# Two-layer attention and mixture-of-experts kernel: ordering of the softmax-sum scratch on the Vector engine, the DRAM view for attention-output stores, and the load waits of the two expert phases

A Trainium2 kernel in raw Bass, reviewed for correctness before it was run.

## The reference

~~~python
import numpy as np
import jax
import jax.numpy as jnp
def _softmax(x, axis=-1):
    return jax.nn.softmax(x, axis=axis)
def _gelu(x):
    return jax.nn.gelu(x, approximate=True)
def _silu(x):
    return jax.nn.silu(x)
def _sigmoid(x):
    return jax.nn.sigmoid(x)
def _layernorm(x, axis=-1, eps=1e-05):
    m = jnp.mean(x, axis=axis, keepdims=True)
    v = jnp.var(x, axis=axis, keepdims=True)
    return (x - m) / jnp.sqrt(v + eps)
def _scatter_add(tgt, idx, src, axis=0):
    return tgt.at[idx].add(src)
def _segment_sum(src, seg, n):
    return jax.ops.segment_sum(src, seg, n)
kernel_name = 'mk_prb_d2_jaxref_r8_de883c'
def setup_inputs(seed: int=0):
    np.random.seed(seed)
    _w = jnp.asarray
    def _L0_attn_setup():
        import jax, jax.numpy as jnp
        import numpy as np
        DM = 128
        NH = 16
        key = jax.random.key(seed)
        ks = jax.random.split(key, 9)
        B, S = (8, 128)
        sc = 1.0 / np.sqrt(DM)
        return {'x': jax.random.normal(ks[0], (B, S, DM), jnp.float32), 'Wq': jax.random.normal(ks[1], (DM, DM), jnp.float32) * sc, 'bq': jax.random.normal(ks[2], (DM,), jnp.float32) * 0.02, 'Wk': jax.random.normal(ks[3], (DM, DM), jnp.float32) * sc, 'bk': jax.random.normal(ks[4], (DM,), jnp.float32) * 0.02, 'Wv': jax.random.normal(ks[5], (DM, DM), jnp.float32) * sc, 'bv': jax.random.normal(ks[6], (DM,), jnp.float32) * 0.02, 'Wo': jax.random.normal(ks[7], (DM, DM), jnp.float32) * sc, 'bo': jax.random.normal(ks[8], (DM,), jnp.float32) * 0.02}
    _L0_attn_in = _L0_attn_setup()
    def _L0_ffn_setup():
        import jax, jax.numpy as jnp
        import numpy as np
        B, S, D, H, E = (4, 256, 128, 512, 8)
        key = jax.random.key(seed)
        ks = jax.random.split(key, 8)
        s_d = 1.0 / np.sqrt(D)
        s_h = 1.0 / np.sqrt(H)
        return {'x': jax.random.normal(ks[0], (B, S, D), dtype=jnp.float32), 'gate_w': jax.random.uniform(ks[1], (E, D), jnp.float32, -s_d, s_d), 'gate_b': jax.random.uniform(ks[2], (E,), jnp.float32, -s_d, s_d), 'w1': jax.random.uniform(ks[3], (E, H, D), jnp.float32, -s_d, s_d), 'b1': jax.random.uniform(ks[4], (E, H), jnp.float32, -s_d, s_d), 'w2': jax.random.uniform(ks[5], (E, D, H), jnp.float32, -s_h, s_h), 'b2': jax.random.uniform(ks[6], (E, D), jnp.float32, -s_h, s_h)}
    _L0_ffn_in = _L0_ffn_setup()
    def _L1_attn_setup():
        import jax, jax.numpy as jnp
        import numpy as np
        N_EMBD = 128
        BLOCK_SIZE = 256
        ATTN_SPAN = 32
        LN_EPS = 1e-05
        def _band_mask(T, span, dtype):
            ones = jnp.ones((T, T), dtype=dtype)
            return jnp.tril(ones, 0) * (1.0 - jnp.tril(ones, -span))
        def _layer_norm(h, w, b):
            mu = jnp.mean(h, axis=-1, keepdims=True)
            var = jnp.var(h, axis=-1, keepdims=True)
            return (h - mu) * jax.lax.rsqrt(var + LN_EPS) * w + b
        key = jax.random.key(seed)
        k_x, k_w, k_b, k_lw = jax.random.split(key, 4)
        B, T, C = (4, BLOCK_SIZE, N_EMBD)
        x = jax.random.normal(k_x, (B, T, C), dtype=jnp.float32)
        lim = 1.0 / np.sqrt(C)
        W_qkv = jax.random.uniform(k_w, (C, 3 * C), minval=-lim, maxval=lim, dtype=jnp.float32)
        b_qkv = jax.random.uniform(k_b, (3 * C,), minval=-lim, maxval=lim, dtype=jnp.float32)
        ln_w = jnp.ones((C,), dtype=jnp.float32)
        ln_b = jnp.zeros((C,), dtype=jnp.float32)
        return {'x': x, 'W_qkv': W_qkv, 'b_qkv': b_qkv, 'ln_w': ln_w, 'ln_b': ln_b}
    _L1_attn_in = _L1_attn_setup()
    def _L1_ffn_setup():
        import jax, jax.numpy as jnp
        import numpy as np
        D_MODEL = 128
        N_EXPERTS = 8
        TOP_K = 2
        HIDDEN = 4 * D_MODEL
        key = jax.random.key(seed)
        ks = jax.random.split(key, 6)
        B, S = (2, 256)
        x = jax.random.normal(ks[0], (B, S, D_MODEL), dtype=jnp.float32)
        shared_w1 = jax.random.normal(ks[1], (HIDDEN, D_MODEL), dtype=jnp.float32) * 0.02
        shared_w2 = jax.random.normal(ks[2], (D_MODEL, HIDDEN), dtype=jnp.float32) * 0.02
        experts_w1 = jax.random.normal(ks[3], (N_EXPERTS, HIDDEN, D_MODEL), dtype=jnp.float32) * 0.02
        experts_w2 = jax.random.normal(ks[4], (N_EXPERTS, D_MODEL, HIDDEN), dtype=jnp.float32) * 0.02
        gate_w = jax.random.normal(ks[5], (N_EXPERTS, D_MODEL), dtype=jnp.float32) * 0.02
        return {'x': x, 'shared_w1': shared_w1, 'shared_w2': shared_w2, 'experts_w1': experts_w1, 'experts_w2': experts_w2, 'gate_w': gate_w}
    _L1_ffn_in = _L1_ffn_setup()
    _d = {'L0_attn_x': _L0_attn_in['x'], 'L0_attn_Wq': _L0_attn_in['Wq'], 'L0_attn_bq': _L0_attn_in['bq'], 'L0_attn_Wk': _L0_attn_in['Wk'], 'L0_attn_bk': _L0_attn_in['bk'], 'L0_attn_Wv': _L0_attn_in['Wv'], 'L0_attn_bv': _L0_attn_in['bv'], 'L0_attn_Wo': _L0_attn_in['Wo'], 'L0_attn_bo': _L0_attn_in['bo'], 'L0_ffn_gate_w': _L0_ffn_in['gate_w'], 'L0_ffn_gate_b': _L0_ffn_in['gate_b'], 'L0_ffn_w1': _L0_ffn_in['w1'], 'L0_ffn_b1': _L0_ffn_in['b1'], 'L0_ffn_w2': _L0_ffn_in['w2'], 'L0_ffn_b2': _L0_ffn_in['b2'], 'L1_attn_W_qkv': _L1_attn_in['W_qkv'], 'L1_attn_b_qkv': _L1_attn_in['b_qkv'], 'L1_attn_ln_w': _L1_attn_in['ln_w'], 'L1_attn_ln_b': _L1_attn_in['ln_b'], 'L1_ffn_shared_w1': _L1_ffn_in['shared_w1'], 'L1_ffn_shared_w2': _L1_ffn_in['shared_w2'], 'L1_ffn_experts_w1': _L1_ffn_in['experts_w1'], 'L1_ffn_experts_w2': _L1_ffn_in['experts_w2'], 'L1_ffn_gate_w': _L1_ffn_in['gate_w']}
    _x0 = _d['L0_attn_x']
    _d['L0_attn_x'] = jax.random.normal(jax.random.fold_in(jax.random.key(seed), 1), (32, 256, 128), dtype=_x0.dtype)
    del _x0
    return _d
def reference(L0_attn_x, L0_attn_Wq, L0_attn_bq, L0_attn_Wk, L0_attn_bk, L0_attn_Wv, L0_attn_bv, L0_attn_Wo, L0_attn_bo, L0_ffn_gate_w, L0_ffn_gate_b, L0_ffn_w1, L0_ffn_b1, L0_ffn_w2, L0_ffn_b2, L1_attn_W_qkv, L1_attn_b_qkv, L1_attn_ln_w, L1_attn_ln_b, L1_ffn_shared_w1, L1_ffn_shared_w2, L1_ffn_experts_w1, L1_ffn_experts_w2, L1_ffn_gate_w):
    def _L0_attn_ref(x, Wq, bq, Wk, bk, Wv, bv, Wo, bo):
        import jax, jax.numpy as jnp
        import numpy as np
        DM = 128
        NH = 16
        B, S, dm = x.shape
        H = NH
        dk = dm // H
        Q = (x @ Wq.T + bq).reshape(B, S, H, dk)
        K = (x @ Wk.T + bk).reshape(B, S, H, dk)
        V = (x @ Wv.T + bv).reshape(B, S, H, dk)
        scores = jnp.einsum('bqhd,bkhd->hbqk', Q, K)
        attn = jax.nn.softmax(scores, axis=1)
        heads = jnp.einsum('hbqk,bkhd->bqhd', attn, V).reshape(B, S, dm)
        return heads @ Wo.T + bo
    def _L0_ffn_ref(x, gate_w, gate_b, w1, b1, w2, b2):
        import jax, jax.numpy as jnp
        import numpy as np
        B, S, D, H, E = (4, 256, 128, 512, 8)
        b, s, d = x.shape
        xf = x.reshape(-1, d)
        logits = xf @ gate_w.T + gate_b
        top1 = jnp.argmax(logits, axis=-1)
        out = jnp.zeros_like(xf)
        n_experts = w1.shape[0]
        for e in range(n_experts):
            h = jax.nn.relu(xf @ w1[e].T + b1[e])
            y = h @ w2[e].T + b2[e]
            out = out + jnp.where((top1 == e)[:, None], y, jnp.zeros((), y.dtype))
        return out.reshape(b, s, d)
    def _L1_attn_ref(x, W_qkv, b_qkv, ln_w, ln_b):
        import jax, jax.numpy as jnp
        import numpy as np
        N_EMBD = 128
        BLOCK_SIZE = 256
        ATTN_SPAN = 32
        LN_EPS = 1e-05
        def _band_mask(T, span, dtype):
            ones = jnp.ones((T, T), dtype=dtype)
            return jnp.tril(ones, 0) * (1.0 - jnp.tril(ones, -span))
        def _layer_norm(h, w, b):
            mu = jnp.mean(h, axis=-1, keepdims=True)
            var = jnp.var(h, axis=-1, keepdims=True)
            return (h - mu) * jax.lax.rsqrt(var + LN_EPS) * w + b
        B, T, C = x.shape
        qkv = x @ W_qkv + b_qkv
        q, k, v = jnp.split(qkv, 3, axis=-1)
        scale = np.sqrt(C * ATTN_SPAN).astype(np.float32)
        scores = jnp.einsum('bid,bjd->bij', q, k) / scale
        scores = scores * _band_mask(T, ATTN_SPAN, x.dtype)[None, :, :]
        out = jnp.einsum('bij,bjd->bid', scores, v)
        return _layer_norm(out, ln_w, ln_b)
    def _L1_ffn_ref(x, shared_w1, shared_w2, experts_w1, experts_w2, gate_w):
        import jax, jax.numpy as jnp
        import numpy as np
        D_MODEL = 128
        N_EXPERTS = 8
        TOP_K = 2
        HIDDEN = 4 * D_MODEL
        B, S, D = x.shape
        T = B * S
        x_flat = x.reshape(T, D)
        shared = jnp.einsum('td,dh->th', x_flat, shared_w1.T)
        shared = jnp.einsum('th,hd->td', jax.nn.silu(shared), shared_w2.T)
        gate_logits = x_flat @ gate_w.T
        top_k_gates, top_k_idx = jax.lax.top_k(gate_logits, TOP_K)
        top_k_gates = jax.nn.softmax(top_k_gates, axis=1)
        gates = jnp.zeros((T, N_EXPERTS), dtype=x.dtype)
        gates = gates.at[jnp.arange(T)[:, None], top_k_idx].set(top_k_gates)
        h = jnp.einsum('td,ehd->teh', x_flat, experts_w1)
        expert_out = jnp.einsum('teh,edh->ted', jax.nn.silu(h), experts_w2)
        selected = jnp.einsum('ted,te->td', expert_out, gates)
        return (shared + selected).reshape(B, S, D)
    x = L0_attn_x
    xn = _layernorm(x, axis=-1)
    x = x + _L0_attn_ref(xn, L0_attn_Wq, L0_attn_bq, L0_attn_Wk, L0_attn_bk, L0_attn_Wv, L0_attn_bv, L0_attn_Wo, L0_attn_bo) + _L0_ffn_ref(xn, L0_ffn_gate_w, L0_ffn_gate_b, L0_ffn_w1, L0_ffn_b1, L0_ffn_w2, L0_ffn_b2)
    xn = _layernorm(x, axis=-1)
    x = x + _L1_attn_ref(xn, L1_attn_W_qkv, L1_attn_b_qkv, L1_attn_ln_w, L1_attn_ln_b) + _L1_ffn_ref(xn, L1_ffn_shared_w1, L1_ffn_shared_w2, L1_ffn_experts_w1, L1_ffn_experts_w2, L1_ffn_gate_w)
    return x
_drawn_inputs = setup_inputs
def setup_inputs(seed=0):
    import zlib
    import numpy as np
    out = dict(_drawn_inputs(seed))
    spreads = {'L1_attn_ln_w': (1.0, 0.2), 'L1_attn_ln_b': (0.0, 0.1)}
    factors = {'L0_attn_bo': 5.743,
     'L0_ffn_b1': 6.29,
     'L0_ffn_b2': 5.04,
     'L1_ffn_shared_w1': 3.068,
     'L1_ffn_shared_w2': 3.024,
     'L1_ffn_experts_w1': 4.308,
     'L1_ffn_experts_w2': 4.284,
     'L1_ffn_gate_w': 5.008}
    for name, (base, spread) in spreads.items():
        noise = np.random.default_rng([zlib.crc32(name.encode()), seed]).standard_normal(out[name].shape)
        drawn = base * np.exp(spread * noise) if base else spread * noise
        out[name] = jnp.asarray(drawn.astype(out[name].dtype))
    for name, factor in factors.items():
        out[name] = (out[name] * factor).astype(out[name].dtype)
    return out
~~~

## The kernel before

This version failed with a data race:

~~~text
RaceCondition: Single-core race (core 0)
WRITE(Z) without proper synchronization with prior op READ(Z) which is DVE instruction #1026, but this WRITE is only synchronized with DVE instructions through #1025.
Prior Instruction I-5337 : DVE Reciprocal wait:S[b_norm]>=61 out=[dt.float32@R_set:[[256, 128], [1, 128]]] in=[dt.float32@Z_set:[[128, 128], [1, 128]]]  update:S[b_r]++1
Current Instruction I-5339 : DVE TensorReduce wait:S[b_exp]>=256 out=[dt.float32@Z_set:[[128, 128], [1, 128]]] in=[dt.float32@Ex_set+12288:[[16384, 128], [1, 128], [128, 32]]] op=AluOpType.add axis=AxisListType.X  update:S[b_sum]++1
~~~

Parts that the change does not touch are left out, as marked.

~~~python
import concourse.bass as bass
from concourse import mybir
from contextlib import ExitStack
F32 = mybir.dt.float32
BF16 = mybir.dt.bfloat16
ALU = mybir.AluOpType
ACT = mybir.ActivationFunctionType
AX = mybir.AxisListType
P = 128
B, S, D = 32, 256, 128
T = B * S
TT = 512
NT = T // TT
SUB = TT // P
NS = T // P
H = 16
DK = D // H
E = 8
HID = 512
HC = HID // P
EPS = 1e-5
SPAN = 32
SCALE1 = 1.0 / float((D * SPAN) ** 0.5)
NPART = 3
KROWS = NPART * NPART * DK
BG = 4
NBG = B // BG
PRIO_NONE = -3.0e38
# ... lines 29 to 36 left out
def is_last(t, n):
    return isinstance(t, int) and t == n - 1
def started(t, k):
    return not isinstance(t, int) or t >= k
def chain(eng, sem, base):
    state = [0]
# ... lines 43 to 58 left out
NORM_LINKS = 8
def layer_kernel(nc, x, Wq, bq, Wk, bk, Wv, bv, Wo, bo, gate0_w, gate0_b, w1_0, b1_0, w2_0, b2_0,
# ... lines 61 to 63 left out
    xnT_d = nc.dram_tensor("xnT_d", [P, T], F32).ap()
    qs_d = nc.dram_tensor("qs_d", [NPART, D, T], BF16).ap()
    ks_d = nc.dram_tensor("ks_d", [NPART, D, T], BF16).ap()
    oT_d = nc.dram_tensor("oT_d", [D, T], F32).ap()
    x1_d = nc.dram_tensor("x1_d", [P, NS, D], F32).ap()
    xn1T_d = nc.dram_tensor("xn1T_d", [P, T], F32).ap()
    ctx = ExitStack()
    with ctx:
        def sb(name, shape, dt=F32, c=ctx):
            return c.enter_context(nc.sbuf_tensor(name, shape, dt))
        def pb(name, shape, c, dt=F32):
            return c.enter_context(nc.psum_tensor(name, shape, dt))
        def sem(name):
            return ctx.enter_context(nc.semaphore(name))
# ... lines 78 to 88 left out
        V = sb("V", [P, NS, D])
        G0 = sb("G0", [P, NS, E])
        G1 = sb("G1", [P, NS, E])
        with ExitStack() as ph:
# ... lines 93 to 131 left out
            WLOADS = 10
            block = ph.enter_context(nc.Block())
            @block.sync
            def _(sp):
# ... lines 136 to 143 left out
                def body(t, s):
                    if started(t, 2):
                        sp.wait_ge(a_xn, t - 1)
                    sp.dma_start(xt[:, s, :, :], x_v[:, bass.ds(t * SUB, SUB), :]).then_inc(a_x[s], 16)
                sweep(sp, NT, body)
            @block.gpsimd
            def _(pool):
# ... lines 151 to 164 left out
                def body(t, s):
                    if not is_last(t, NT):
                        norm(t + 1, 1 - s)
                    for n in range(2):
# ... lines 169 to 180 left out
            def _(dve):
# ... lines 182 to 198 left out
                def body(t, s):
                    if not is_last(t, NT):
                        norm(t + 1, 1 - s, (8 * (t + 1 - (1 - s)) + 16))
                    for n in range(2):
# ... lines 203 to 205 left out
                    dve.wait_ge(a_v, t + 1)
                    dve.tensor_tensor(V[:, bass.ds(t * SUB, SUB), :], pV[:],
                                      bv_bc[:].unsqueeze(1).broadcast_to([P, SUB, D]), ALU.add)
                    dve.tensor_tensor(G0[:, bass.ds(t * SUB, SUB), :], pL[:],
                                      gb_bc[:].unsqueeze(1).broadcast_to([P, SUB, E]), ALU.add)\
                       .then_inc(a_vs, 1)
# ... lines 212 to 214 left out
            def _(pe):
# ... lines 216 to 231 left out
                def body(t, s):
                    if not is_last(t, NT):
                        transpose(t + 1, 1 - s)
                    pe.wait_ge(a_xT, t + 1)
# ... lines 236 to 250 left out
            def _(act):
                def copy_x(t, s):
# ... lines 253 to 257 left out
                    act.wait_ge(a_xT, t + 1)
                    act.dma_start(xnT_d[:, bass.ds(t * TT, TT)], xnT[:, s, :]).then_inc(a_xTd[s], 16)
                act.wait_ge(a_w, 16 * WLOADS)
                def body(t, s):
                    if not is_last(t, NT):
                        copy_x(t + 1, 1 - s)
                    if started(t, 1):
                        act.wait_ge(a_low, 2 * t)
                        act.wait_ge(a_mid, 2 * t)
                    if started(t, 2):
                        act.wait_ge(a_pd[s], 16 * (t - s))
                    for n, (ps, bias) in enumerate(((pQ, bqc), (pK, bkc))):
                        act.wait_ge(a_q, 2 * t + n + 1)
                        act.activation(qf[:, n, :], ps[:], ACT.Identity, bias=bias[:]).then_inc(a_qf, 1)
                        act.activation(parts[:, s, n, 0, :], ps[:], ACT.Identity, bias=bias[:])\
                           .then_inc(a_qf, 1)
                    for n, dst in enumerate((qs_d, ks_d)):
                        act.wait_ge(a_low, 2 * t + n + 1)
                        act.wait_ge(a_mid, 2 * t + n + 1)
                        act.dma_start(dst[:, :, bass.ds(t * TT, TT)].rearrange("a d t -> d a t"),
                                      parts[:, s, n, :, :]).then_inc(a_pd[s], 16)
                copy_x(0, 0)
                sweep(act, NT, body)
                for s in range(2):
                    act.wait_ge(a_pd[s], 16 * NT)
                    act.wait_ge(a_xTd[s], 8 * NT)
        with ExitStack() as ph:
            qk = sb("qk", [KROWS, 2, 2, T], BF16, ph)
            Ex = sb("Ex", [P, 4, B, P], F32, ph)
            Vh = sb("Vh", [P, 2, NS, DK], F32, ph)
            mg = sb("mg", [P, P, NBG], F32, ph)
            negm = sb("negm", [P, P], F32, ph)
            mh = sb("mh", [P, 2, P], BF16, ph)
            ml = sb("ml", [P, 2, P], BF16, ph)
            Z = sb("Z", [P, P], F32, ph)
            R = sb("R", [P, 2, P], F32, ph)
            Oev = sb("Oev", [P, 2, NBG, P], F32, ph)
            pA = pb("pA", [P, 2, BG, P], ph)
            pB = pb("pB", [P, 2, 2, BG, P], ph)
            pO = pb("pO", [P, NBG, P], ph)
            b_qk = [sem("b_qk0"), sem("b_qk1")]
            b_z = sem("b_z")
            b_s1 = sem("b_s1")
            b_red = sem("b_red")
            b_nm = sem("b_nm")
            b_mh = sem("b_mh")
            b_m = sem("b_m")
            b_s2 = sem("b_s2")
            b_exp = sem("b_exp")
            b_sum = sem("b_sum")
            b_r = sem("b_r")
            b_norm = sem("b_norm")
            b_vh = sem("b_vh")
            b_pv = sem("b_pv")
            b_oev = sem("b_oev")
            b_od = [sem("b_od0"), sem("b_od1")]
            LOADS = 12 * 16
            oT_v = oT_d.rearrange("d (g c h q) -> d g c h q", g=NBG, c=BG, h=2)
            block = ph.enter_context(nc.Block())
            @block.sync
            def _(sp):
                def load(h, s):
                    for i in range(NPART):
                        for j in range(NPART):
                            r = (NPART * i + j) * DK
                            sp.dma_start(qk[r:r + DK, s, 0, :], qs_d[i, bass.ds(h * DK, DK), :])\
                              .then_inc(b_qk[s], 16)
                    for i in range(NPART):
                        r = NPART * i * DK
                        sp.dma_start(qk[r:r + NPART * DK, s, 1, :],
                                     ks_d[:, bass.ds(h * DK, DK), :]).then_inc(b_qk[s], 16)
                def store(h, w, qh):
                    sp.wait_ge(b_oev, w + 1)
                    for c in range(BG):
                        sp.dma_start(oT_v[bass.ds(h * DK, DK), :, c, qh, :],
                                     Oev[32 * c:32 * c + DK, qh, :, :]).then_inc(b_od[qh], 16)
                def body(h, s):
                    if started(h, 1):
                        sp.wait_ge(b_s2, 16 * h)
                    if not is_last(h, H):
                        load(h + 1, 1 - s)
                    if started(h, 1):
                        store(h - 1, 2 * h - 1, 1)
                    store(h, 2 * h, 0)
                load(0, 0)
                sweep(sp, H, body)
                store(H - 1, 2 * H - 1, 1)
                for qh in range(2):
                    sp.wait_ge(b_od[qh], 16 * BG * H)
            @block.tensor
            def _(pe):
                def s1_group(n, head_slot, qh, kc, g):
                    if not isinstance(n, int) or n >= 2:
                        pe.wait_ge(b_red, n - 1)
                    for c in range(BG):
                        tok = (BG * g + c) * S
                        ins = nc.tensor.matmul(pA[:, g % 2, c, :],
                                               qk[:, head_slot, 1, tok + kc * P:tok + kc * P + P],
                                               qk[:, head_slot, 0, tok + qh * P:tok + qh * P + P],
                                               start=True, stop=True)
                    ins.then_inc(b_s1, 1)
                def s2_group(n, u, s, j, g):
                    qh, kc = j // 2, j % 2
                    if not isinstance(n, int) or n >= 2:
                        pe.wait_ge(b_exp, n - 1)
                    for k in range(2):
                        for i, m in enumerate((mh, ml)):
                            nc.tensor.matmul(pB[:, g % 2, k, :, :], identb[:],
                                             m[:, j % 2, :].unsqueeze(1).broadcast_to([P, BG, P]),
                                             start=(i == 0), stop=False, skip_group_check=True)
                        for c in range(BG):
                            tok = (2 * BG * g + BG * k + c) * S
                            ins = nc.tensor.matmul(pB[:, g % 2, k, c, :],
                                                   qk[:, s, 1, tok + kc * P:tok + kc * P + P],
                                                   qk[:, s, 0, tok + qh * P:tok + qh * P + P],
                                                   start=False, stop=(c == BG - 1), skip_group_check=True)
                    ins.then_inc(b_s2, 1)
                def pv_group(v, s, j, g):
                    kc = j % 2
                    for k in range(2):
                        for c in range(BG):
                            b = 2 * BG * g + BG * k + c
                            ins = nc.tensor.matmul(pO[32 * c:32 * c + DK, b // BG, :],
                                                   Vh[:, s, 2 * b + kc, :], Ex[:, j, b, :],
                                                   start=(kc == 0 and (b // BG) % 4 == 0), stop=(kc == 1),
                                                   skip_group_check=True)
                    if g == 3:
                        ins.then_inc(b_pv, 1)
                def pv_waits(v, h, j):
                    pe.wait_ge(b_norm, v + 1)
                    if j == 0:
                        pe.wait_ge(b_vh, h + 1)
                    if j % 2 == 0:
                        if not isinstance(h, int) or 2 * h + j // 2 > 0:
                            pe.wait_ge(b_oev, 2 * h + j // 2)
                def body(h, s):
                    for j in range(4):
                        u = 4 * h + j
                        first_pv = started(h, 1) or j >= 2
                        lag_j, lag_s = (j - 2, s) if j >= 2 else (j + 2, 1 - s)
                        for g in range(NBG):
                            if j < 3:
                                s1_group(8 * (u + 1) + g, s, (j + 1) // 2, (j + 1) % 2, g)
                            elif not is_last(h, H):
                                if g == 0:
                                    pe.wait_ge(b_qk[1 - s], (h + 1 - (1 - s)) * (LOADS // 2) + LOADS)
                                s1_group(8 * (u + 1) + g, 1 - s, 0, 0, g)
                            if g % 2 == 1:
                                if g == 1:
                                    pe.wait_ge(b_m, u + 1)
                                s2_group(4 * u + g // 2, u, s, j, g // 2)
                                if first_pv:
                                    if g == 1:
                                        pv_waits(u - 2, h if j >= 2 else h - 1, lag_j)
                                    pv_group(u - 2, lag_s, lag_j, g // 2)
                pe.wait_ge(b_z, 1)
                pe.wait_ge(b_qk[0], LOADS)
                for g in range(NBG):
                    s1_group(g, 0, 0, 0, g)
                sweep(pe, H, body)
                for j in (2, 3):
                    pv_waits(4 * (H - 1) + j, H - 1, j)
                    for g in range(4):
                        pv_group(4 * (H - 1) + j, 1, j, g)
            @block.vector
            def _(dve):
                def maxima(u, m):
                    for g in range(NBG):
                        dve.wait_ge(b_s1, 8 * u + g + 1)
                        dve.tensor_reduce(mg[:, :, g], pA[:, g % 2, :, :].rearrange("p b q -> p q b"),
                                          AX.X, ALU.max).then_inc(b_red, 1)
                    dve.wait_ge(b_red, 8 * u + 8)
                    if not isinstance(u, int) or u >= 1:
                        dve.wait_ge(b_m, u)
                    dve.tensor_reduce(negm[:], mg[:], AX.X, ALU.max, negate=True).then_inc(b_nm, 1)
                    dve.wait_ge(b_nm, u + 1)
                    if not isinstance(u, int) or u >= 2:
                        dve.wait_ge(b_s2, 4 * (u - 1))
                    dve.tensor_copy(mh[:, m, :], negm[:]).then_inc(b_mh, 1)
                    dve.wait_ge(b_mh, u + 1)
                    dve.tensor_tensor(ml[:, m, :], negm[:], mh[:, m, :], ALU.subtract).then_inc(b_m, 1)
                def sums(u, j):
                    dve.wait_ge(b_exp, 4 * u + 4)
                    dve.tensor_reduce(Z[:], Ex[:, j, :, :].rearrange("p b q -> p q b"), AX.X, ALU.add)\
                       .then_inc(b_sum, 1)
                    dve.wait_ge(b_sum, u + 1)
                    if not isinstance(u, int) or u >= 2:
                        dve.wait_ge(b_norm, u - 1)
                    dve.reciprocal(R[:, j % 2, :], Z[:]).then_inc(b_r, 1)
                def body(h, s):
                    for j in range(4):
                        u = 4 * h + j
                        if not (is_last(h, H) and j == 3):
                            maxima(u + 1, (j + 1) % 2)
                        sums(u, j)
                dve.memset(pO[:], 0.0).then_inc(b_z, 1)
                maxima(0, 0)
                sweep(dve, H, body)
            @block.scalar
            def _(act):
                def evac(h, qh):
                    w = 2 * h + qh
                    act.wait_ge(b_pv, 2 * w + 2)
                    if started(h, 1):
                        act.wait_ge(b_od[qh], 16 * BG * h)
                    act.copy(Oev[:, qh, :, :], pO[:]).then_inc(b_oev, 1)
                def body(h, s):
                    if started(h, 2):
                        act.wait_ge(b_pv, 4 * (h - 1))
                    act.copy(Vh[:, s, :, :], V[:, :, bass.ds(h * DK, DK)]).then_inc(b_vh, 1)
                    for j in range(4):
                        u = 4 * h + j
                        if started(h, 1):
                            act.wait_ge(b_pv, u - 3)
                        for g in range(4):
                            act.wait_ge(b_s2, 4 * u + g + 1)
                            act.activation(Ex[:, j, 2 * BG * g:2 * BG * (g + 1), :],
                                           pB[:, g % 2, :, :, :].rearrange("p k b q -> p (k b) q"),
                                           ACT.Exp).then_inc(b_exp, 1)
                        if j == 1 and started(h, 1):
                            evac(h - 1, 1)
                        if j == 3:
                            evac(h, 0)
                sweep(act, H, body)
                evac(H - 1, 1)
            @block.gpsimd
            def _(pool):
                def body(h, s):
                    for j in range(4):
                        u = 4 * h + j
                        pool.wait_ge(b_r, u + 1)
                        pool.tensor_tensor(Ex[:, j, :, :], Ex[:, j, :, :],
                                           R[:, j % 2, :].unsqueeze(1).broadcast_to([P, B, P]),
                                           ALU.mult).then_inc(b_norm, 1)
# ... lines 492 to 503 left out
        with ExitStack() as ph:
# ... lines 505 to 520 left out
            NW = 2 * E + 1
            SMALL = 9
# ... lines 523 to 562 left out
            def _(act):
                def one(k, s, w1, w2, e):
                    act.wait_ge(c_tr, k + 1)
                    act.copy(w1T[:, bass.ds(k, 1), :], p1[:, s, :].unsqueeze(1)).then_inc(c_ev1, 1)
                act.wait_ge(c_b1, 1)
                act.copy(b1T[:].rearrange("p e c -> p (e c)"), pb1[:])
                groups(act, one)
            @block.vector
            def _(dve):
                def one(k, s, w1, w2, e):
                    dve.wait_ge(c_tr, k + 1)
                    dve.tensor_copy(w2T[:, bass.ds(k, 1), :, :], p2[:, s, :, :].unsqueeze(1)).then_inc(c_ev2, 1)
                groups(dve, one)
                link = chain(dve, c_g, 0)
# ... lines 577 to 584 left out
                link(pool.memset(mdiag[:], 1.0))
                link(pool.memset(mcross[:], 1.0))
                link(pool.affine_select(out=mdiag[:], in_=mdiag[:], compare_op=ALU.is_ge, fill=0.0, base=0,
                                        pattern=[[1, P]], channel_multiplier=-1))
                link(pool.affine_select(out=mdiag[:], in_=mdiag[:], compare_op=ALU.is_ge, fill=0.0,
                                        base=SPAN - 1, pattern=[[-1, P]], channel_multiplier=1))
                link(pool.affine_select(out=mcross[:], in_=mcross[:], compare_op=ALU.is_ge, fill=0.0,
                                        base=SPAN - 1 - P, pattern=[[-1, P]], channel_multiplier=1))
        with ExitStack() as ph:
            xnT = sb("d_xnT", [P, 2, TT], F32, ph)
            oT = sb("d_oT", [P, 2, TT], F32, ph)
            acc = sb("d_acc", [P, 2, SUB, D], F32, ph)
            gt = sb("d_gt", [P, 2, SUB, E], F32, ph)
            gT = sb("d_gT", [E + 1, 2, TT], F32, ph)
            hT = sb("d_hT", [P, 2, HC, TT], F32, ph)
            st = sb("d_st", [P, SUB, 6], F32, ph)
            mean = sb("d_mean", [P, SUB], F32, ph)
            tmp = sb("d_tmp", [P, SUB], F32, ph)
            rs = sb("d_rs", [P, SUB], F32, ph)
            xn = sb("d_xn", [P, SUB, D], F32, ph)
            xn1T = sb("d_xn1T", [P, TT], F32, ph)
            pH = pb("d_pH", [P, HC, TT], ph)
            pY = pb("d_pY", [P, 2, SUB, D], ph)
            pC = pb("d_pC", [P, SUB, D], ph)
            pL = pb("d_pL", [P, SUB, E], ph)
            d_x = [sem("d_x0"), sem("d_x1")]
            d_ones = sem("d_ones")
            d_gt = sem("d_gt")
            d_gTp = sem("d_gTp")
            d_gT = sem("d_gT")
            d_c = sem("d_c")
            d_up = sem("d_up")
            d_h = sem("d_h")
            d_y = sem("d_y")
            d_acc = sem("d_acc")
            d_ln = sem("d_ln")
            d_ve = sem("d_ve")
            d_rs = sem("d_rs")
            d_xn = sem("d_xn")
            d_tr = sem("d_tr")
            d_xT = sem("d_xT")
            d_lg = sem("d_lg")
            d_lgs = sem("d_lgs")
            d_x1d = [sem("d_x1d0"), sem("d_x1d1")]
            d_xTd = sem("d_xTd")
            TPT = 1 + E
            block = ph.enter_context(nc.Block())
            @block.sync
            def _(sp):
                def body(t, s):
                    if started(t, 2):
                        sp.wait_ge(d_y, E * (t - 1))
                        sp.wait_ge(d_x1d[s], 8 * (t - s))
                        sp.wait_ge(d_xn, t - 1)
                    sp.dma_start(xnT[:, s, :], xnT_d[:, bass.ds(t * TT, TT)]).then_inc(d_x[s], 16)
                    sp.dma_start(oT[:, s, :], oT_d[:, bass.ds(t * TT, TT)]).then_inc(d_x[s], 16)
                    sp.dma_start(acc[:, s, :, :], x_v[:, bass.ds(t * SUB, SUB), :]).then_inc(d_x[s], 16)
                sweep(sp, NT, body)
            @block.tensor
            def _(pe):
                def up(t, s, e):
                    if e == 0:
                        pe.wait_ge(d_x[s], 24 * (t - s) + 48)
                    for c in range(HC):
                        if started(t, 1) or e > 0:
                            pe.wait_ge(d_h, HC * (E * t + e - 1) + c + 1)
                        nc.tensor.matmul(pH[:, c, :], w1T[:, e, c * P:(c + 1) * P], xnT[:, s, :],
                                         start=True, stop=True).then_inc(d_up, 1)
                def down(t, s, e):
                    n = E * t + e
                    pe.wait_ge(d_h, HC * (n + 1))
                    if started(t, 1) or e >= 2:
                        pe.wait_ge(d_acc, TPT * t + e - (0 if e >= 2 else 1))
                    for j in range(SUB):
                        for c in range(HC):
                            ins = nc.tensor.matmul(pY[:, e % 2, j, :], hT[:, e % 2, c, j * P:(j + 1) * P],
                                                   w2T[:, e, c, :], start=(c == 0), stop=(c == HC - 1))
                    ins.then_inc(d_y, 1)
                def choice(t, s):
                    pe.wait_ge(d_gt, t + 1)
                    if started(t, 1):
                        pe.wait_ge(d_xT, t)
                    for j in range(SUB):
                        ins = nc.tensor.transpose(pC[0:E, j, :], gt[:, s, j, :], ident[:])
                    ins.then_inc(d_gTp, 1)
                def project(t, s):
                    pe.wait_ge(d_gT, t + 1)
                    for j in range(SUB):
                        nc.tensor.matmul(pC[:, j, :], oT[:, s, j * P:(j + 1) * P], wT[:, 3, :],
                                         start=True, stop=False)
                        ins = nc.tensor.matmul(pC[:, j, :], gT[:, s, j * P:(j + 1) * P], b2x[:],
                                               start=False, stop=True)
                    ins.then_inc(d_c, 1)
                def next_norm(t, s):
                    pe.wait_ge(d_xn, t + 1)
                    for j in range(SUB):
                        ins = nc.tensor.transpose(pC[:, j, :], xn[:, j, :], ident[:])
                    ins.then_inc(d_tr, 1)
                def next_logits(t):
                    pe.wait_ge(d_xT, t + 1)
                    if started(t, 1):
                        pe.wait_ge(d_lgs, t)
                    for j in range(SUB):
                        ins = nc.tensor.matmul(pL[:, j, :], xn1T[:, j * P:(j + 1) * P], g1T[:],
                                               start=True, stop=True)
                    ins.then_inc(d_lg, 1)
                def body(t, s):
                    for e in range(E):
                        if e < E - 1:
                            up(t, s, e + 1)
                        elif not is_last(t, NT):
                            up(t + 1, 1 - s, 0)
                        if started(t, 1) and e == 1:
# ... lines 698 to 711 left out
            def _(act):
                def body(t, s):
                    for e in range(E):
                        n = E * t + e
                        if started(t, 1) or e >= 2:
                            act.wait_ge(d_y, n - 1)
                        for c in range(HC):
# ... lines 719 to 727 left out
                def copy_xn(t):
# ... lines 729 to 733 left out
                    act.wait_ge(d_xT, t + 1)
                    act.dma_start(xn1T_d[:, bass.ds(t * TT, TT)], xn1T[:]).then_inc(d_xTd, 16)
                act.wait_ge(d_ones, 1)
                sweep(act, NT, body)
# ... lines 738 to 740 left out
            def _(dve):
# ... lines 742 to 754 left out
                def logits(t):
                    dve.wait_ge(d_lg, t + 1)
                    dve.tensor_copy(G1[:, bass.ds(t * SUB, SUB), :], pL[:]).then_inc(d_lgs, 1)
                def body(t, s):
                    if started(t, 2):
                        dve.wait_ge(d_y, E * (t - 1))
                    dve.tensor_copy(gt[:, s, :, :], G0[:, bass.ds(t * SUB, SUB), :]).then_inc(d_gt, 1)
                    dve.wait_ge(d_gt, t + 1)
                    dve.wait_ge(d_x[s], 24 * (t - s) + 48)
# ... lines 764 to 789 left out
            def _(pool):
                def body(t, s):
                    pool.wait_ge(d_acc, TPT * (t + 1))
                    pool.dma_start(x1_d[:, bass.ds(t * SUB, SUB), :], acc[:, s, :, :]).then_inc(d_x1d[s], 16)
                    pool.wait_ge(d_ln, t + 1)
                    norm_factors(pool, chain(pool, d_ve, NORM_LINKS * t), st[:], mean[:], rs[:], tmp[:],
                                 *(c[:] for c in norm_c)).then_inc(d_rs, 1)
                sweep(pool, NT, body)
                for s in range(2):
                    pool.wait_ge(d_x1d[s], 8 * NT)
        with ExitStack() as ph:
            m1 = sb("g_m1", [P, NS], F32, ph)
# ... lines 802 to 826 left out
                dve.wait_ge(g_e, 1)
                link(dve.tensor_scalar(c1[:], m2[:], 1.0, None, ALU.add))
                link(dve.reciprocal(m1[:], c1[:]))
                link(dve.tensor_tensor(m2[:], m2[:], m1[:], ALU.mult))
                link(dve.tensor_tensor(oh1[:], oh1[:], bc(m1), ALU.mult))
                link(dve.tensor_tensor(oh2[:], oh2[:], bc(m2), ALU.mult))
                link(dve.tensor_tensor(G1[:], oh1[:], oh2[:], ALU.add))
            @block.scalar
            def _(act):
                act.wait_ge(g_d, 1)
                act.activation(m2[:], m2[:], ACT.Exp).then_inc(g_e, 1)
        with ExitStack() as ph:
            xnT = sb("f_xnT", [P, 2, TT], F32, ph)
            acc = sb("f_acc", [P, 2, SUB, D], F32, ph)
            qkT = sb("f_qkT", [P, 2, TT], F32, ph)
            v = sb("f_v", [P, SUB, D], F32, ph)
            sm = sb("f_sm", [P, 2, 3, P], F32, ph)
            o = sb("f_o", [P, SUB, D], F32, ph)
            hT = sb("f_hT", [P, 2, HC, TT], F32, ph)
            st = sb("f_st", [P, SUB, 6], F32, ph)
            mean = sb("f_mean", [P, SUB], F32, ph)
            tmp = sb("f_tmp", [P, SUB], F32, ph)
            rs = sb("f_rs", [P, SUB], F32, ph)
            pH = pb("f_pH", [P, HC, TT], ph)
            pY = pb("f_pY", [P, 2, SUB, D], ph)
            pM = pb("f_pM", [P, 2, TT], ph)
            NE = E + 1
            f_x = [sem("f_x0"), sem("f_x1")]
            f_up = sem("f_up")
            f_h = sem("f_h")
            f_y = sem("f_y")
            f_acc = sem("f_acc")
            f_qk = sem("f_qk")
            f_qks = sem("f_qks")
            f_v = sem("f_v")
            f_vs = sem("f_vs")
            f_s = sem("f_s")
            f_sm = sem("f_sm")
            f_o = sem("f_o")
            f_os = sem("f_os")
            f_ln = sem("f_ln")
            f_ve = sem("f_ve")
            f_rs = sem("f_rs")
            f_out = [sem("f_out0"), sem("f_out1")]
            TPT = NE + 1
            weight = [2 * E] + list(range(E, 2 * E))
            block = ph.enter_context(nc.Block())
            @block.sync
            def _(sp):
                def body(t, s):
                    if started(t, 2):
                        sp.wait_ge(f_y, NE * (t - 1))
                        sp.wait_ge(f_out[s], 8 * (t - s))
                    sp.dma_start(xnT[:, s, :], xn1T_d[:, bass.ds(t * TT, TT)]).then_inc(f_x[s], 16)
                    sp.dma_start(acc[:, s, :, :], x1_d[:, bass.ds(t * SUB, SUB), :]).then_inc(f_x[s], 16)
                sweep(sp, NT, body)
            @block.tensor
            def _(pe):
                def up(t, s, e):
                    k = (s + e) % 2
                    if e == 0:
                        pe.wait_ge(f_x[s], 16 * (t - s) + 32)
                    for c in range(HC):
                        if started(t, 1) or e > 0:
                            pe.wait_ge(f_h, HC * (NE * t + e - 1) + c + 1)
                        nc.tensor.matmul(pH[:, c, :], w1T[:, weight[e], c * P:(c + 1) * P], xnT[:, s, :],
                                         start=True, stop=True).then_inc(f_up, 1)
                def down(t, s, e):
                    k = (s + e) % 2
                    pe.wait_ge(f_h, HC * (NE * t + e + 1))
                    if started(t, 1) or e >= 2:
                        pe.wait_ge(f_acc, TPT * t + e - (1 if e >= 2 else 2))
                    for j in range(SUB):
                        for c in range(HC):
                            ins = nc.tensor.matmul(pY[:, k, j, :], hT[:, k, c, j * P:(j + 1) * P],
                                                   w2T[:, weight[e], c, :], start=(c == 0), stop=(c == HC - 1))
                    ins.then_inc(f_y, 1)
                def project_qk(t, s):
                    if started(t, 1):
                        pe.wait_ge(f_os, t)
                    for n in range(2):
                        nc.tensor.matmul(pM[:, n, :], wqkv[:, n * D:(n + 1) * D], xnT[:, s, :],
                                         start=True, stop=True).then_inc(f_qk, 1)
                def project_v(t, s):
                    pe.wait_ge(f_qks, 2 * t + 1)
                    for j in range(SUB):
                        ins = nc.tensor.matmul(pM[:, 0, j * P:(j + 1) * P], xnT[:, s, j * P:(j + 1) * P],
                                               wqkv[:, 2 * D:3 * D], start=True, stop=True)
                    ins.then_inc(f_v, 1)
                def scores(t, b):
                    pe.wait_ge(f_qks, 2 * t + 2)
                    if b == 0:
                        pe.wait_ge(f_vs, t + 1)
                    for n, (key, query) in enumerate(((0, 0), (1, 1), (0, 1))):
                        ins = nc.tensor.matmul(pM[:, b, n * P:(n + 1) * P],
                                               qkT[:, 1, (2 * b + key) * P:(2 * b + key + 1) * P],
                                               qkT[:, 0, (2 * b + query) * P:(2 * b + query + 1) * P],
                                               start=True, stop=True)
                    ins.then_inc(f_s, 1)
                def attend(t):
                    pe.wait_ge(f_sm, 4 * t + 4)
                    for b in range(2):
                        nc.tensor.matmul(pM[:, 0, 2 * b * P:(2 * b + 1) * P], sm[:, b, 0, :],
                                         v[:, 2 * b, :], start=True, stop=True)
                        nc.tensor.matmul(pM[:, 0, (2 * b + 1) * P:(2 * b + 2) * P], sm[:, b, 1, :],
# ... lines 932 to 935 left out
                def body(t, s):
                    for e in range(NE):
                        if e < NE - 1:
                            up(t, s, e + 1)
                        elif not is_last(t, NT):
                            up(t + 1, 1 - s, 0)
                        if e == 1:
# ... lines 943 to 954 left out
            def _(act):
                def body(t, s):
                    for e in range(NE):
                        n = NE * t + e
                        k = (s + e) % 2
                        if started(t, 1) or e >= 2:
                            act.wait_ge(f_y, n - 1)
                        for c in range(HC):
                            act.wait_ge(f_up, HC * n + c + 1)
# ... lines 964 to 973 left out
            def _(dve):
                def add_expert(t, s, e):
                    k = (s + e) % 2
                    dve.wait_ge(f_y, NE * t + e + 1)
                    if e:
                        dve.wait_ge(f_acc, TPT * t + e)
# ... lines 980 to 986 left out
                def body(t, s):
                    dve.wait_ge(f_x[s], 16 * (t - s) + 32)
                    dve.tensor_copy(gt[:], G1[:, bass.ds(t * SUB, SUB), :]).then_inc(f_gt, 1)
                    dve.wait_ge(f_gt, t + 1)
                    link = chain(dve, f_ln, t * LINKS)
                    for e in range(NE):
                        add_expert(t, s, e)
                        if e == 1:
# ... lines 995 to 1016 left out
                        if e == 7:
# ... lines 1018 to 1024 left out
                            link(dve.tensor_tensor(o[:], o[:], lnb[:].unsqueeze(1).broadcast_to([P, SUB, D]),
                                                   ALU.add))
                    dve.wait_ge(f_acc, TPT * t + NE)
                    dve.tensor_tensor(acc[:, s, :, :], acc[:, s, :, :], o[:], ALU.add).then_inc(f_acc, 1)
                LINKS = 4
# ... lines 1030 to 1033 left out
            def _(pool):
                def body(t, s):
# ... lines 1036 to 1038 left out
                    pool.wait_ge(f_acc, TPT * (t + 1))
                    pool.dma_start(out_v[:, bass.ds(t * SUB, SUB), :], acc[:, s, :, :]).then_inc(f_out[s], 16)
                sweep(pool, NT, body)
                for s in range(2):
                    pool.wait_ge(f_out[s], 8 * NT)
_INS = ['L0_attn_x', 'L0_attn_Wq', 'L0_attn_bq', 'L0_attn_Wk', 'L0_attn_bk', 'L0_attn_Wv', 'L0_attn_bv',
# ... lines 1045 to 1047 left out
def kernel(**inputs):
# ... lines 1049 to 1054 left out
    for name in _INS:
        a = _np.ascontiguousarray(inputs[name])
        arrays[f"in_{name}_dram"] = a
        args.append(nc.dram_tensor(f"in_{name}_dram", a.shape, _mybir.dt.from_np(a.dtype),
                                   kind="ExternalInput").ap())
    args.append(nc.dram_tensor("out_0_dram", (B, S, D), _mybir.dt.float32, kind="ExternalOutput").ap())
# ... lines 1061 to 1064 left out
~~~

## The change

The batch-axis softmax phase keeps one scratch tile `Z` for the sum of exponentials and takes its reciprocal into a double-buffered `R`. The change makes each new sum wait until the previous reciprocal has read `Z`, because the final step has no maxima work in between to supply that order. The attention-output store now views `oT_d` with the head as its own axis, so the loop index selects a head directly. The load waits on the sync engine in the two expert phases are reordered and written in an equivalent form.

~~~diff
--- before.py
+++ after.py
@@ -311,9 +311,9 @@
             b_pv = sem("b_pv")
             b_oev = sem("b_oev")
             b_od = [sem("b_od0"), sem("b_od1")]
             LOADS = 12 * 16
-            oT_v = oT_d.rearrange("d (g c h q) -> d g c h q", g=NBG, c=BG, h=2)
+            oT_v = oT_d.rearrange("(n d) (g c h q) -> n d g c h q", d=DK, g=NBG, c=BG, h=2)
             block = ph.enter_context(nc.Block())
             @block.sync
             def _(sp):
                 def load(h, s):
@@ -328,9 +328,9 @@
                                      ks_d[:, bass.ds(h * DK, DK), :]).then_inc(b_qk[s], 16)
                 def store(h, w, qh):
                     sp.wait_ge(b_oev, w + 1)
                     for c in range(BG):
-                        sp.dma_start(oT_v[bass.ds(h * DK, DK), :, c, qh, :],
+                        sp.dma_start(oT_v[bass.ds(h, 1), :, :, c, qh, :].squeeze(0),
                                      Oev[32 * c:32 * c + DK, qh, :, :]).then_inc(b_od[qh], 16)
                 def body(h, s):
                     if started(h, 1):
                         sp.wait_ge(b_s2, 16 * h)
@@ -436,8 +436,10 @@
                     dve.tensor_copy(mh[:, m, :], negm[:]).then_inc(b_mh, 1)
                     dve.wait_ge(b_mh, u + 1)
                     dve.tensor_tensor(ml[:, m, :], negm[:], mh[:, m, :], ALU.subtract).then_inc(b_m, 1)
                 def sums(u, j):
+                    if not isinstance(u, int) or u >= 1:
+                        dve.wait_ge(b_r, u)
                     dve.wait_ge(b_exp, 4 * u + 4)
                     dve.tensor_reduce(Z[:], Ex[:, j, :, :].rearrange("p b q -> p q b"), AX.X, ALU.add)\
                        .then_inc(b_sum, 1)
                     dve.wait_ge(b_sum, u + 1)
@@ -632,10 +634,10 @@
             @block.sync
             def _(sp):
                 def body(t, s):
                     if started(t, 2):
+                        sp.wait_ge(d_x1d[s], 8 * (t - s))
                         sp.wait_ge(d_y, E * (t - 1))
-                        sp.wait_ge(d_x1d[s], 8 * (t - s))
                         sp.wait_ge(d_xn, t - 1)
                     sp.dma_start(xnT[:, s, :], xnT_d[:, bass.ds(t * TT, TT)]).then_inc(d_x[s], 16)
                     sp.dma_start(oT[:, s, :], oT_d[:, bass.ds(t * TT, TT)]).then_inc(d_x[s], 16)
                     sp.dma_start(acc[:, s, :, :], x_v[:, bass.ds(t * SUB, SUB), :]).then_inc(d_x[s], 16)
@@ -874,10 +876,10 @@
             @block.sync
             def _(sp):
                 def body(t, s):
                     if started(t, 2):
-                        sp.wait_ge(f_y, NE * (t - 1))
                         sp.wait_ge(f_out[s], 8 * (t - s))
+                        sp.wait_ge(f_y, NE * t - NE)
                     sp.dma_start(xnT[:, s, :], xn1T_d[:, bass.ds(t * TT, TT)]).then_inc(f_x[s], 16)
                     sp.dma_start(acc[:, s, :, :], x1_d[:, bass.ds(t * SUB, SUB), :]).then_inc(f_x[s], 16)
                 sweep(sp, NT, body)
             @block.tensor
~~~

## The check

The check is the build for the chip, then a run in the instruction-level simulator with its race detector on. The run must end, and the outputs must be finite and agree with the reference within bounds. The ways it can end:

A. it passes
B. a data race: two accesses to the same memory (SBUF, PSUM or DRAM) that nothing orders, a PSUM bank conflict among them
C. a semaphore race: a wait that different increments can meet, or an increment or clear that is not ordered with a wait and can change what the wait sees
D. deadlock or hang: instructions wait on each other for ever, whether the build finds the cycle, the simulator stops, or the run times out
E. NaN or inf turns up in an output or on the way
F. wrong values: finite, but they differ from the reference by more than the check allows
G. a read of memory that was never written or still holds another tile's data, or an access out of bounds
H. the build refuses the kernel: no space, an operand or instruction that the hardware rules do not allow, or a check of the builder such as low-precision accumulation
I. the chip stops the program with an error

## The review, before the run

**Z, the place that raced.** The report names `u = 63`: `b_exp>=256` is `4*63+4`. For earlier `u`, `maxima(u + 1, ...)` sits between two `sums` calls. Its DVE waits, such as `dve.wait_ge(b_nm, u + 1)`, come after the previous reciprocal in DVE order and so cover it. The guard `if not (is_last(h, H) and j == 3)` drops that work once.

The new `dve.wait_ge(b_r, u)` closes the gap. Reciprocals 0..u-1 give `b_r = u`, so at `u = 63` the wait needs 63, and I-5337 supplies the 63rd. DVE alone increments `b_r`, in order, and the increment waited for is always earlier in its own stream. There is no deadlock and no ambiguous wait. `u = 0` is skipped, as it should be.

**Rest of the last step.**
- R: `R[:, 1, :]` is rewritten after `b_norm >= 62`, so Pool's use at `u = 61` is finished.
- Pool: it waits `b_r >= 64`.
- PE tail: it waits `b_norm >= 63` and `64`, and `b_oev >= 31`, which is `evac(15, 0)`. That evacuation needs `b_pv >= 62`, supplied inside the last body by the lagged group `v = 61`.
- ACT: `evac(15, 1)` needs `b_pv >= 64` and `b_od[1] >= 960`; both are reached.
- SP: it ends on `16*BG*H = 1024` per half, which is 4 DMAs × 16 heads × 16.

**oT_v.** `(n d)` is 16×8 and `(g c h q)` is 8×4×2×128 = 8192. `oT_v[bass.ds(h, 1), :, :, c, qh, :]` is [1, 8, 8, 128], and `squeeze(0)` leaves [8, 8, 128], the shape of `Oev[32*c:32*c+DK, qh, :, :]`. Row `h*8 + d` is the same address as before. The one open point is the builder's handling of `squeeze` on a dynamic slice.

**Phase D loads.** The three waits are the same set in a new order, and all precede the first DMA.
- `8*(t - s)` is 16 per earlier tile in the slot.
- `E*(t - 1)` covers every `down` through tile t-2.
- `d_xn >= t - 1` covers the normalisation of tile t-2.
- `oT` is covered through `d_x1d`: the x1 store waits for all of `d_acc`, which should include the projection add.

Reordering could hang only if one wait needed work issued after another; SP issues nothing between them.

**Phase F loads.** `NE * t - NE` equals `NE * (t - 1)`. `f_out[s] >= 8*(t - s)` protects `acc`, and `f_y` protects `xnT`. Several DMAs behind one wait on the first is the pattern that `load` in the softmax phase already uses.

**Counts in the later phases.**
- D `down`: with `TPT = 9`, `e = 0` waits `9t-1` (expert 7 of the previous tile), `e = 1` waits `9t`, and `e >= 2` waits `9t+e`. With the projection add coming last, each of these covers the last reader of its `pY` slot.
- F `down`: with `TPT = 10`, waits of `10t-2`, `10t-1` and `10t+e-1` release the same `pY[:, k]` slot. `k = (s+e)%2` stays consistent with nine experts.
- `hT`: it is reused after `n-1` downs, which is correct in both phases.
- F `gt`: it is overwritten only after the previous body's `f_acc` wait on its last reader.

**PSUM.** The softmax phase uses 2+4+2 banks, D uses 4+2+1+1 and F uses 4+2+2. By the Trainium skill's "PSUM — Partial Sum Buffer", a start flag clears bits over a whole bank and quadrant. The groups in `pC` and the visible `attend` run one after another, so none loses a partial sum.

**Masks and numerics.** `mdiag` keeps 0 ≤ i-j ≤ 31 and `mcross` keeps 128+q-p ≤ 31, both matching the reference. The changed lines alter no arithmetic.

**Least trusted place.** The weight-transpose phase, D, the gate phase and F come after the earlier stopping point, so the failed run did not exercise them. Parts of their DVE, ACT and PE bodies are not shown. A same-engine DVE hazard like the one on `Z` could still sit there, though the visible parts are consistently guarded.

Chances: A 0.66, B 0.13, C 0.03, D 0.04, E 0.01, F 0.06, G 0.01, H 0.05, I 0.01.

Forecast: A

## The result

The version passed the check.

## Why

**Z, the place that failed before.** The earlier report names the reciprocal with `b_norm>=61` and the reduce with `b_exp>=256`. From `dve.wait_ge(b_norm, u - 1)` the first belongs to u = 62. From `4 * u + 4` the second belongs to u = 63. The tool said that the write was ordered only through DVE instruction #1025, and the reciprocal is #1026.

In every step from u = 1 to u = 62, `maxima(u + 1, ...)` stands between two calls of `sums`. Its waits on DVE's own later work, such as `dve.wait_ge(b_nm, u + 1)`, come after the reciprocal in DVE order and so cover it. The guard `if not (is_last(h, H) and j == 3)` removes that block once, at u = 63. This explains why the report falls on the last pair, while 62 earlier ones with the same code drew none.

The new lines put `dve.wait_ge(b_r, u)` before the reduce. At u = 63 the wait needs 63, and reciprocals 0 to 62 give exactly 63. Only DVE increments `b_r`, and all 63 increments stand earlier in its own stream.

Small slips there would break it (not run):
- `u + 1` would need reciprocal u, which stands after the wait in the same DVE stream. DVE would wait for ever.
- Waiting on `b_sum` would cover only the reduce before the reciprocal. The race would stay.
- Placing the wait after the `tensor_reduce` would order nothing that matters.

**The oT view.** Splitting rows as `(n d)` with d = 8 sends head h, row d to h*8 + d, the same address as `bass.ds(h * DK, DK)`. That matches the head-major layout of the reference's `reshape(B, S, dm)`. The slice after `squeeze(0)` is [8, 8, 128], equal to `Oev[32 * c:32 * c + DK, qh, :, :]`. The pass shows that the builder accepts this `squeeze`; whether `h` is a run-time index there depends on `sweep`, whose lines are left out. Writing `(d n)` would place row d of head h at d*16 + h, giving finite wrong values; keeping `h * DK` as the index would run past 16 heads from h = 2 on (both not run).

**The load waits.** In phase D the three waits are the same set, all before the first `dma_start`. SP issues nothing between them, so order cannot decide progress. In phase F, `NE * t - NE` equals `NE * (t - 1)`. `8 * (t - s)` is 16 for each earlier tile in the slot, the full increment of one store per tile. Dropping the `d_x1d` or `f_out` wait would let a load into `acc` overtake the store that still reads it (not run).

**Accumulation in shared banks.** This code is unchanged, but the earlier run stopped before its values could be judged. In `pB` each k is one bank: `mh` starts it and covers every column, and all later matmuls add. In `pO` four batch groups share a bank. `start=(kc == 0 and (b // BG) % 4 == 0)` clears the bits once per bank and quadrant, so the other columns overwrite at kc = 0 and add at kc = 1. With a start on every group at both kc, the second half would replace the first (not run).

**What the evidence does not settle.** Only the `Z` wait is tied to the earlier failure by a tool message. No run separates the other three edits, so whether any of them was needed is open. For the lines left out, the pass itself is the evidence.

## On a chip

The Trainium skill's "ScalarE: Activation LUTs" gives a measured `Exp` error of up to 165 ULP on trn2 for inputs in [1,2). Nothing shown says whether the simulator reproduces that, so the numerical margin on a chip is open. Nothing shown is a run on a chip, so its timing is open too.

## The review in hindsight

The forecast was right. The step that decided it was tying `b_exp>=256` to u = 63 and finding that `if not (is_last(h, H) and j == 3)` removes the only work that ordered the reciprocal before the next sum. Counting `b_r` to 63 at that trip then showed both that the wait suffices and that it cannot hang.

It also traced the drain of the last step through Pool, PE, ACT and SP, where a wrong count could have stopped the run. The `squeeze` question was rightly left to the builder.

One gap is real. The PSUM paragraph cites the rule that a start flag clears a whole bank and quadrant, but closes it only for `pC` and `attend`. In the lines shown, the places where one start flag serves several column ranges of a bank are `pB` and `pO`, with `skip_group_check=True`. Their flags could have been worked out from the code. They hold, so the forecast did not suffer.

## What to carry to other kernels

When a loop's last trip skips a block, ask which orderings that block supplied by accident. A scratch buffer written and read on one engine may be ordered only by waits inside the skipped work, as `Z` was here.

When adding a wait on an engine's own semaphore, count the increments that stand before it in that engine's stream. The count must include the instruction to be ordered or a later compute instruction of the same engine that stands before the wait, and must not include any that comes after the wait.
